# A change to a kernel

A Trainium2 kernel in raw Bass. Each change is traced through the code before it is run; then its result is given, and at the end why.

## The inputs

From the reference program:

~~~python
kernel_name = 'mk_adaln_attn_ffn_d1_seqx_r4_05c4d5'
~~~

The reference program's inputs, by name, type and shape:

~~~text
x: float32 [2, 1024, 256]
cond_1024: float32 [2, 256]
L0_cond_gate_w: float32 [768, 4]
L0_cond_gate_b: float32 [4]
L0_cond_time_w: float32 [256, 8]
L0_cond_time_b: float32 [8]
L0_cond_ew1: float32 [4, 256, 1024]
L0_cond_eb1: float32 [4, 1024]
L0_cond_ew2: float32 [4, 1024, 256]
L0_cond_eb2: float32 [4, 256]
L0_cond_sw1: float32 [256, 1024]
L0_cond_sb1: float32 [1024]
L0_cond_sw2: float32 [1024, 256]
L0_cond_sb2: float32 [256]
L0_attn_w_qkv: float32 [768, 256]
L0_attn_w_proj: float32 [256, 256]
L0_cond2_conv_b: float32 [256]
L0_cond2_Wp: float32 [256, 128]
L0_cond2_bp: float32 [128]
L0_cond2_Ws: float32 [256, 64]
L0_cond2_bs: float32 [64]
L0_cond2_A_log: float32 [64]
L0_cond2_dt_log: float32 [64]
L0_cond2_Wo: float32 [64, 256]
L0_cond2_bo: float32 [256]
L0_ffn_Wr: float32 [256, 8]
L0_ffn_br: float32 [8]
L0_ffn_W1: float32 [8, 256, 1024]
L0_ffn_W2: float32 [8, 1024, 256]
~~~

## The kernel

This version passes the check below. Parts that the changes do not touch are left out, as marked.

~~~python
from contextlib import ExitStack
import concourse.bass as bass
from concourse import mybir
F32 = mybir.dt.float32
F32R = mybir.dt.float32r
BF16 = mybir.dt.bfloat16
I32 = mybir.dt.int32
ALU = mybir.AluOpType
ACT = mybir.ActivationFunctionType
AX = mybir.AxisListType.X
P = 128
NB, L, C = 2, 1024, 256
CK = C // P
T = NB * L
LT = L // P
TT = T // P
FF = 1024
FC = FF // P
NE, TOPK = 4, 2
STEPS = NB * (1 + TOPK)
QUADS = STEPS * FC // 4
QB = QUADS // NB
H, D = 16, 16
HG = 4
GROUPS = NB * H // HG
# ... lines 26 to 32 stand in the diff
REGION = [(0, L3), (L3, 2 * L3), (2 * L3, L)]
CUTS = [[(max(a, 512 * t) - 512 * t, min(z, 512 * t + 512) - 512 * t, r)
         for r, (a, z) in enumerate(REGION) if max(a, 512 * t) < min(z, 512 * t + 512)] for t in range(2)]
Q_PART = (0, 0, 1)
K_PART = (0, 1, 0)
TERMS = len(Q_PART)
LANE = 64
STACKED = TERMS * D
LOADS = 2 * TERMS
UNITS = HG * LT
QK_AT = [(1, 15), (1, 23), (2, 15), (2, 23)]
VALUES_AFTER = [5, 6] + [2 * v + 4 for v in range(2, LT + LT)]
FIRST_VALUES_AFTER = [7, 8, 9, 10] + [2 * v + 4 for v in range(4, LT + LT)]
TURN_AFTER = [3, 4]
EARLY = 7
RMS_EPS = 1.1920928955078125e-07
NORM_EPS = 1e-12
def layer_kernel(nc, a, out):
    with ExitStack() as ctx:
        def sem(name):
            return ctx.enter_context(nc.semaphore(name))
        base = -(-nc.sbuf_base // 64) * 64
        ARENA = 204 * 1024
        ctx.enter_context(nc.sbuf_tensor("arena", [P, ARENA // 4], F32))
        cursor = [base]
        def sb(name, shape, dt, at=None):
            size = 1
            for s in shape[1:]:
                size *= s
            size *= 2 if dt == BF16 else 4
            if at is None:
                at = cursor
            off = at[0]
            at[0] = off + -(-size // 32) * 32
            assert at[0] <= base + ARENA, (name, at[0] - base - ARENA)
            return nc.alloc_sbuf_tensor_at(name, shape, dt, offset=off)
# ... lines 69 to 80 left out
        eb2_col = sb("eb2_col", [P, CK, NE], F32)
        sb2_col = sb("sb2_col", [P, CK], F32)
        b1_col = sb("b1_col", [P, STEPS * FC], F32)
        convb_col = sb("convb_col", [P, CK], F32)
        bp_b = sb("bp_b", [P, 1], F32)
        bp_c = sb("bp_c", [P, 1], F32)
        bs_col = sb("bs_col", [P, 1], F32)
        wp_sb = sb("wp_sb", [P, CK, 2 * N], F32)
        ws_sb = sb("ws_sb", [P, CK, N], F32)
        wo_sb = sb("wo_sb", [P, C], F32)
        bo_col = sb("bo_col", [P, CK], F32)
        bo_at = cursor[0]
        bo_wide = sb("bo_wide", [P, CK, P], F32)
        bo_high = sb("bo_high", [2, C], F32R, [bo_at])
        bo_part = sb("bo_part", [2, C], F32, [bo_at])
        bo_row = sb("bo_row", [2, C], F32)
        bo_split = sb("bo_split", [2, C], F32R)
        ones_r = sb("ones_r", [2, P], F32R)
        wowr = sb("wowr", [P, NB, RE], F32)
        blr_row = sb("blr_row", [P, RE], F32)
        wr_sb = sb("wr_sb", [P, CK, RE], F32)
# ... lines 102 to 107 stand in the diff
        iota_start = sb("iota_start", [P, TW + 1], F32)
        iota_lane = sb("iota_lane", [P, P], F32)
        iota_tile = sb("iota_tile", [P, TILES], F32)
        pick_row = sb("pick_row", [NB, NB, P], F32)
        piece_sum = sb("piece_sum", [P, CK, NB, 4], F32)
        region_w = sb("region_w", [P, 5, CK, NE], F32)
        sil = sb("sil", [P, 3, CK, NB], F32)
        gs = sb("gs", [NB, 12, 8], F32)
        gsc = sb("gsc", [NB, 12], F32)
        picked = sb("picked", [P, NB, 8], F32)
        scale_col = sb("scale_col", [P, QUADS, 3], F32)
        eb2w = sb("eb2w", [P, CK, NB, NE], F32)
        bias_col = sb("bias_col", [P, CK, NB, 3], F32)
        expert_i = sb("expert_i", [1, NB, TOPK], I32)
        decay = sb("decay", [P, 7], F32)
        route = sb("route", [P, TT, RE], F32)
        prob = sb("prob", [P, TT], F32)
        v_inv2 = sb("v_inv2", [P, TT, H], F32)
        token_s = sb("token_s", [P, TILES], I32)
        act_warm = sb("act_warm", [1, 1], F32)
        prob_s = sb("prob_s", [P, TILES], F32)
        tile_i = sb("tile_i", [P, TILES], I32)
        stage = cursor[0]
        at = [stage]
# ... lines 132 to 155 left out
        at = [x_at[0]]
        parts = [sb(f"parts_{i}", [P, 2, L], F32R, at) for i in range(2)]
        assert at[0] <= x_at[1]
        at = [y_at]
# ... lines 160 to 166 left out
        at = [after_x]
# ... lines 168 to 175 left out
        at = [wq_at]
        y_r = sb("y_r", [P, LT, HG], F32, at)
        y_d = sb("y_d", [P, LT, HG], F32, at)
        ctx_tm = sb("ctx_tm", [P, TT, C], F32, at)
        ctxT = [sb(f"ctxT_{i}", [P, 2, CK, P], F32, at) for i in range(2)]
        after_b = at[0]
        WE = 16384
        top = base + ARENA - RE * WE
        w_all = sb("w_all", [P, RE, CK * FF + FC * C], F32, [top])
        spare = (base + ARENA - after_b) // WE
        at = [stage]
        x2T = sb("x2T", [P, CK, T], F32, at)
        convT = sb("convT", [P, CK, T], F32, at)
        woT = sb("woT", [P, CK, P], F32, [at[0]])
        lane_hot = sb("lane_hot", [P, TT, P], F32R, at)
        tile_hot = sb("tile_hot", [P, TT, 3, TW], F32R, at)
        under_route = -(-(at[0] - top) // WE)
        x3_tm = sb("x3_tm", [P, TT, C], F32, [stage + 16384])
        at = [split_at + 16384]
        gate_b = sb("gate_b", [P, L], F32, at)
        gate_e = sb("gate_e", [P, L], F32, at)
        gate_c = sb("gate_c", [P, L], F32, at)
# ... lines 198 to 205 stand in the diff
        sl = sb("sl", [P, TT], F32, at)
        past = sb("past", [P, TT, TW + 1], F32, at)
        in_tile = sb("in_tile", [P, TT, TW], F32, at)
        tile_of = sb("tile_of", [P, TT], F32, at)
# ... lines 210 to 217 stand in the diff
        x2s = [sb(f"x2s_{i}", [P, C], F32, at) for i in range(2)]
        xsT_hi = [sb(f"xsT_hi{i}", [P, CK, P], F32R, at) for i in range(2)]
        xsT_lo = [sb(f"xsT_lo{i}", [P, CK, P], F32R, at) for i in range(2)]
        fh = [sb(f"fh_{i}", [P, FF], F32, at) for i in range(2)]
        w1b_at = at[0] - 4 * FF
        fhT_hi = sb("fhT_hi", [P, FC, P], F32R, at)
        fhT_lo = sb("fhT_lo", [P, FC, P], F32R, at)
        fo = [sb(f"fo_{i}", [P, C], F32, at) for i in range(2)]
        assert at[0] <= top
        at = [w1b_at]
        w1b_hi = sb("w1b_hi", [P, 2, CK * 512], F32R, at)
        w1b_lo = sb("w1b_lo", [P, 2, CK * 512], F32R, at)
        assert at[0] <= top
        psum = ctx.enter_context(nc.psum_tensor("psum", [P, 8, 512], F32))
        def bank(i):
            return psum[:, i, :]
        def setup_bank(m):
            return bank((4, 5, 6, 7, 3, 0, 1, 2, 2, 3, 0, 1)[m])
        def qkv_bank(i):
# ... lines 237 to 244 stand in the diff
        x3_d = nc.dram_tensor("x3_d", [T, C], F32).ap()
        x2_d = nc.dram_tensor("x2_d", [T, C], F32).ap()
        x3_rows = x3_d.rearrange("(b n i p) c -> n p b i c", b=NB, n=2, p=P)
        out_rows = out.rearrange("b l c -> (b l) c")
        x_first = sem("x_first")
        x_in = [sem(f"x_in{b}") for b in range(NB)]
        const_in = sem("const_in")
        wproj_in = sem("wproj_in")
        b1_in = sem("b1_in")
        bias_in = sem("bias_in")
        late_in = sem("late_in")
        consts_made = sem("consts_made")
        ones_made = sem("ones_made")
        pool_step = sem("pool_step")
        setup_filled = sem("setup_filled")
        hi_out = sem("hi_out")
        lo_out = sem("lo_out")
        gate_read = sem("gate_read")
        gate_logits = sem("gate_logits")
        gate_exp = sem("gate_exp")
# ... lines 265 to 320 left out
        neg_abs = sem("neg_abs")
        soft_log = sem("soft_log")
        soft_exp = sem("soft_exp")
        tanh_done = sem("tanh_done")
        state_out = sem("state_out")
        wo_turned = sem("wo_turned")
        wo_out = sem("wo_out")
        wowr_made = sem("wowr_made")
        wowr_out = sem("wowr_out")
        wowr_base = sem("wowr_base")
        bo_ready = sem("bo_ready")
        bo_spread = sem("bo_spread")
        x3_made = sem("x3_made")
        x3_out = sem("x3_out")
        logits_made = sem("logits_made")
        logits_out = sem("logits_out")
        route_done = sem("route_done")
        onehot_done = sem("onehot_done")
        ranks_made = sem("ranks_made")
        rstep = sem("rstep")
# ... lines 341 to 346 stand in the diff
        xs_in = [sem(f"xs_in{i}") for i in range(2)]
        xs_turned = sem("xs_turned")
        x_hi_out = sem("x_hi_out")
        x_lo_out = sem("x_lo_out")
        w1_hi = sem("w1_hi")
        w1_split = sem("w1_split")
        w1_used = sem("w1_used")
        w2_hi = sem("w2_hi")
        w2_split = sem("w2_split")
        w2_used = sem("w2_used")
        fh_out = sem("fh_out")
        fh_turned = sem("fh_turned")
        fhT_hi_out = sem("fhT_hi_out")
        fhT_lo_out = sem("fhT_lo_out")
        fo_out = sem("fo_out")
        x2_stored = sem("x2_stored")
        rows_base = sem("rows_base")
        x2s_in = [sem(f"x2s_in{i}") for i in range(2)]
        out_stored = [sem(f"out_stored{i}") for i in range(2)]
        def wide(ap, axis, n):
            v = ap.unsqueeze(axis)
            shape = list(v.shape)
            shape[axis] = n
            return v.to_broadcast(shape)
        def after(eng, s, value):
            if not isinstance(value, int) or value > 0:
# ... lines 373 to 396 left out
        def steps(eng, step):
            for s in range(RE - 2):
                step(s, s % 2, s // 2)
            with eng.Fori((RE - 2) // 2, (TILES - 3) // 2) as m:
                step(2 * m, 0, m)
                step(2 * m + 1, 1, m)
            for s in range(TILES - 3, TILES - 1):
                step(s, s % 2, s // 2)
        def is_tile(s):
            return not isinstance(s, int) or 0 <= s < TILES
# ... lines 407 to 420 left out
        def _(sp):
            def load_x(i0, i1, done):
                sp.dma_start(x_tm[:, i0:i1, :], a["x"].rearrange("b (i p) c -> p (b i) c", p=P)[:, i0:i1, :])\
                    .then_inc(done, 16)
            chosen = {}
            def load_pair(s, i, k):
                n = 4 * s + 2 * i + k
                after(sp, w_split, 2 * n - 2)
# ... lines 429 to 435 left out
                sp.dma_start(raw1[k][:], w1.rearrange("(k p) f -> p k f", p=P)[:, :, bass.ds(f0, 2 * P)])\
                    .then_inc(raw_in[k], 16)
                sp.dma_start(raw2[k][:], w2.rearrange("(f p) c -> p f c", p=P)[:, bass.ds(f0 // P, 2), :])\
                    .then_inc(raw_in[k], 16)
            def store_parts(b, k):
                u = 4 * b + k
                sp.wait_ge(part_lo, 2 * u + 2 if b == 0 else 8 + k + 1)
                sp.dma_start(parts_d[b, k].rearrange("s p n -> p s n"), parts[u % 2][:].bitcast(F32))\
# ... lines 444 to 449 left out
            sp.dma_start(qkv_raw[:], a["w_qkv"].rearrange("(r p) c -> p r c", p=P)).then_inc(wproj_in, 16)
            sp.dma_start(proj_raw[:], a["w_proj"].rearrange("(r p) c -> p r c", p=P)).then_inc(wproj_in, 16)
            for k in range(2):
                load_pair(0, 1, k)
            for dst, src in ((eb2_col[:, 0, :], a["eb2"][:, 0:P].rearrange("e p -> p e")),
                             (eb2_col[:, 1, :], a["eb2"][:, P:C].rearrange("e p -> p e")),
                             (sb2_col[:], col(a["sb2"]))):
                sp.dma_start(dst, src, allow_slow_non_contiguous=True).then_inc(bias_in, 16)
            sp.wait_ge(wowr_base, 1)
            for dst, src in late_consts:
                sp.dma_start(dst, src, allow_slow_non_contiguous=True).then_inc(late_in, 16)
            def choose(s):
                if s % 3:
                    b, k = s // 3, s % 3 - 1
                    chosen[s] = sp.value_load(expert_i[0:1, b, k:k + 1], min_val=0, max_val=NE - 1)
            def load_b1(s):
                src = a["eb1"][bass.ds(chosen[s], 1), :].rearrange("e f -> (e f)") if s % 3 else a["sb1"]
                sp.dma_start(b1_col[:, s * FC:(s + 1) * FC], col(src),
                             allow_slow_non_contiguous=True).then_inc(b1_in, 16)
            sp.wait_ge(experts_known, 1)
# ... lines 470 to 485 left out
            def load_stacks(g):
# ... lines 487 to 489 left out
                if g == 0:
                    sp.wait_ge(turned, 8)
                elif g >= 2:
                    sp.wait_ge(scored, HG * LT * (g - 1))
                for kk, (stack, order) in enumerate(((q_stack, Q_PART), (k_stack, K_PART))):
                    if g < 2 or hg % 2 == 0:
                        u = 4 * b + cq + 2 * kk
                        sp.wait_ge(parts_out[u % 2], 16 * (u // 2 + 1))
                    for t, s in enumerate(order):
                        src = parts_d[b, cq + 2 * kk, s, r, :].rearrange("(j l d) n -> l d j n", l=2, d=D)
                        for lane in range(2):
                            row = LANE * lane + D * t
                            sp.dma_start(stack[g % 2][row:row + D, :, :].bitcast(F32), src[lane])\
                                .then_inc(stack_in[g % 2], 16)
            def load_expert(e):
                at_e = w_all[:, RE - 1 - e, :]
                sp.dma_start(at_e[:, 0:CK * FF].rearrange("p (k f) -> p k f", k=CK),
                             a["W1"][e].rearrange("(k p) f -> p k f", p=P)).then_inc(expert_in[e], 16)
                sp.dma_start(at_e[:, CK * FF:].rearrange("p (f c) -> p f c", f=FC),
                             a["W2"][e].rearrange("(f p) c -> p f c", p=P)).then_inc(expert_in[e], 16)
            load_stacks(0)
            sp.wait_ge(unit_done, 2 * FC * STEPS)
            for g in range(1, GROUPS):
                load_stacks(g)
                if 2 <= g <= 3:
                    for k in range(2):
                        store_parts(1, 2 * g - 4 + k)
                if g == 3:
                    for e in range(spare):
                        load_expert(e)
            for b in range(NB):
                sp.wait_ge(x2_done, (b + 1) * LT // 2)
                sp.dma_start(x2_d[b * L:(b + 1) * L, :].rearrange("(i p) c -> p i c", p=P),
                             x_tm[:, b * LT:(b + 1) * LT, :]).then_inc(x2_stored, 16)
            sp.wait_ge(proj_made, TT // 2)
            sp.wait_ge(ctxT_out, TT // 2)
            for e in range(spare, RE - under_route):
# ... lines 527 to 533 stand in the diff
            for e in range(RE - under_route, RE):
                load_expert(e)
            sp.wait_ge(x2_stored, 16 * NB)
            for i in range(2):
                sp.wait_ge(out_stored[i], 16 * ((TILES + 1 - i) // 2))
        @block.gpsimd
        def _(pool):
            steps = [0]
            def link(ins):
                steps[0] += 1
                ins.then_inc(pool_step, 1)
# ... lines 545 to 556 stand in the diff
            pool.iota(iota_e[:], pattern=[[1, RE]], base=0, channel_multiplier=0,
                      allow_small_or_imprecise_dtypes=True)
            pool.iota(iota_tok[:], pattern=[[P, TT]], base=0, channel_multiplier=0,
                      allow_small_or_imprecise_dtypes=True)
            pool.iota(iota_start[:], pattern=[[P, TW + 1]], base=0, channel_multiplier=0,
# ... lines 562 to 568 stand in the diff
            def split_quad(q):
                for k in range(4):
                    u = 4 * q + k
                    pair, j = k // 2, k % 2
                    if j == 0:
                        pool.wait_ge(raw_in[pair], 32 * (q + 1))
                    after(pool, unit_done, 2 * u - 6)
                    pool.sem_inc(pool_passed, 1)
                    r1, r2 = raw1[pair][:, :, j * P:(j + 1) * P], raw2[pair][:, j, :]
                    pool.tensor_copy(w1h[k][:], r1)
                    pool.tensor_copy(w2h[k][:], r2).then_inc(w_part, 1)
                    pool.wait_ge(w_part, u + 1)
                    pool.tensor_tensor(w1l[k][:], r1, w1h[k][:].bitcast(F32), ALU.subtract).then_inc(w1_ready, 1)
                    pool.tensor_tensor(w2l[k][:], r2, w2h[k][:].bitcast(F32), ALU.subtract)\
                        .then_inc(w_split, 1)
            split_quad(0)
            with pool.Fori(1, QUADS) as q:
                split_quad(q)
            pool.wait_ge(unit_done, 2 * FC * STEPS)
            for i in range(2):
                pool.memset(v_ones[i][:, :, :, D:VW], 0.0).then_inc(v_base, 1)
# ... lines 590 to 610 left out
            pool.tensor_copy(ones_r[:], ones[0:2, :])
# ... lines 612 to 616 left out
            pool.tensor_tensor(bo_split[:], bo_row[:], bo_part[:], ALU.subtract).then_inc(bo_ready, 1)
            pool.wait_ge(bo_ready, 3)
            pool.tensor_copy(bo_wide[:], wide(bo_col[:], 2, P)).then_inc(bo_spread, 1)
# ... lines 620 to 624 left out
            pool.wait_ge(tokens_known, 1)
            pool.wait_ge(x2_stored, 16 * NB)
            pool.wait_ge(x3_stored, 16 * 2 * NB)
            def gather(dst, src, s, done):
                pool.indirect_dma_start(out=dst, out_offset=None, in_=src[:, :],
                                        in_offset=bass.IndirectOffsetOnAxis(ap=token_s[:, s:s + 1], axis=0),
                                        bounds_check=T - 1, oob_is_err=False).then_inc(done, 16)
# ... lines 632 to 641 left out
            for s in range(TILES):
                if s + 1 < TILES:
                    load_x2(s + 1)
                if s + 3 < TILES:
                    load_x3(s + 3)
                pool.wait_ge(fo_out, s + 1)
                pool.indirect_dma_start(out=out_rows,
                                        out_offset=bass.IndirectOffsetOnAxis(ap=token_s[:, s:s + 1], axis=0),
                                        in_=fo[s % 2][:], in_offset=None,
                                        bounds_check=T - 1, oob_is_err=False).then_inc(out_stored[s % 2], 16)
        @block.scalar
        def _(act):
            act.dma_start(b1_col[:, 0:FC], col(a["sb1"]), allow_slow_non_contiguous=True).then_inc(b1_in, 16)
            for dst, src in ((cond_col[:, 0, :], a["cond"][:, 0:P].rearrange("b p -> p b")),
# ... lines 656 to 660 left out
                act.dma_start(dst, src, allow_slow_non_contiguous=True).then_inc(const_in, 16)
            def hi_parts(m):
                act.wait_ge(setup_filled, m + 1)
                src = setup_bank(m)
                if m < 8:
                    b, c, t = m // 4, m % 2, m // 2 % 2
                    for n, (x0, x1, r) in enumerate(CUTS[t]):
                        ins = act.activation(x_hi[b][:, c, 512 * t + x0:512 * t + x1], src[:, x0:x1], ACT.Copy,
# ... lines 669 to 671 left out
                if m < 10:
                    dst = wq_h[:, m - 8, 0:512]
                else:
                    src = src.rearrange("p (k r) -> p k r", k=CK)
                    dst = wq_h[:, :, 512:768] if m == 10 else projT[:]
                act.copy(dst, src).then_inc(hi_out, 1)
# ... lines 678 to 706 left out
            def exp_unit(g, u):
# ... lines 708 to 712 left out
                act.activation(pexp[mt % 2][:, 2 * j:2 * j + 2, 512 * h:512 * h + 512],
                               psum[:, 2 * r:2 * r + 2, :], ACT.Exp, scale=D ** -0.5)\
# ... lines 715 to 829 left out
            def gelu_tile(s, i):
                act.wait_ge(w1_used, 2 * s + 2)
                after(act, fh_turned, s - 1)
                act.activation(fh[i][:].rearrange("p (h n) -> p h n", h=2),
                               psum[:, 2 * i:2 * i + 2, :], ACT.Gelu).then_inc(fh_out, 1)
            def w1_hi_parts(s, e):
                if isinstance(s, int) and s < RE:
                    act.wait_ge(expert_in[s], 32)
                for h in range(2):
                    if not isinstance(s, int) or s > 2:
# ... lines 840 to 842 left out
                    act.copy(split_quarter(w1b_hi if isinstance(s, int) and s == 1 else w_hi, h), quarter(e, h))\
# ... lines 844 to 871 left out
            act.activation(act_warm[:], ones[0:1, 0:1], ACT.Gelu)
# ... lines 873 to 881 left out
        def _(dve):
            def chain(s):
                n = [0]
                def link(ins):
                    n[0] += 1
                    ins.then_inc(s, 1)
                    dve.wait_ge(s, n[0])
                return link
            def stt(out, in0, scalar, in1, op0, op1):
                return dve.scalar_tensor_tensor(out=out, in0=in0, scalar=scalar, in1=in1, op0=op0, op1=op1)
            def lo_part(m):
                dve.wait_ge(hi_out, m + 1)
                src = setup_bank(m)
                if m < 8:
                    c = slice(512 * (m // 2 % 2), 512 * (m // 2 % 2) + 512)
                    dst, hi = x_lo[m // 4][:, m % 2, c], x_hi[m // 4][:, m % 2, c]
                elif m < 10:
                    dst, hi = wq_l[:, m - 8, 0:512], wq_h[:, m - 8, 0:512]
                else:
                    src = src.rearrange("p (k r) -> p k r", k=CK)
                    dst, hi = wq_l[:, :, 512:768], wq_h[:, :, 512:768]
                dve.tensor_tensor(dst, src, hi.bitcast(F32), ALU.subtract).then_inc(lo_out, 1)
# ... lines 904 to 913 left out
            def region_weights():
                dve.wait_ge(const_in, 16 * CONSTS)
                link(dve.tensor_scalar(region_w[:, 3], by_group[:, 0], 1.0 / L, None, ALU.mult))
                link(stt(region_w[:, 0], by_group[:, 1], 1.0 / (L - L3), region_w[:, 3], ALU.mult, ALU.add))
                link(stt(region_w[:, 1], by_group[:, 2], 1.0 / (L - L3), region_w[:, 3], ALU.mult, ALU.add))
                stt(region_w[:, 2], by_group[:, 2], 1.0 / (L - L3), region_w[:, 0], ALU.mult, ALU.add)\
# ... lines 920 to 927 left out
            def gate_shift():
# ... lines 929 to 933 left out
                dve.tensor_scalar(gs[:, 5, 0:NE], gs[:, 0, 0:NE], gsc[:, 0:1], None, ALU.subtract)\
# ... lines 935 to 940 left out
            def gate_top(k):
                left = gs[:, 7 if k == 0 else 10, 0:NE]
                link(dve.tensor_reduce(gsc[:, 3 + k:4 + k], left, AX, ALU.max))
                link(dve.tensor_scalar(gs[:, 11, 0:NE], left, gsc[:, 3 + k:4 + k], None, ALU.is_equal))
                link(stt(gs[:, 11, 0:NE], gs[:, 11, 0:NE], -8.0, iota_e[0:NB, 0:NE], ALU.mult, ALU.add))
                link(dve.tensor_reduce(gsc[:, 5 + k:6 + k], gs[:, 11, 0:NE], AX, ALU.min))
                link(dve.tensor_scalar(gs[:, 8 + k, 0:NE], gs[:, 11, 0:NE], gsc[:, 5 + k:6 + k], None,
                                       ALU.is_equal))
                if k == 0:
                    link(stt(gs[:, 10, 0:NE], gs[:, 8, 0:NE], -2.0, left, ALU.mult, ALU.add))
            def gate_row():
# ... lines 952 to 956 left out
                stt(gs[:, 5, 4:8], gs[:, 9, 0:NE], gs[:, 5, 1:2], gs[:, 10, 0:NE], ALU.mult, ALU.add)\
# ... lines 958 to 963 left out
            def gate_scales():
                for q in range(2):
                    for r, left_out in ((0, 2.0), (1, 1.0)):
                        stt(by_pass[:, :, 1:3, q, r], picked[:, :, 2:4], left_out, picked[:, :, 0:2],
                            ALU.not_equal, ALU.mult)
                    dve.tensor_copy(by_pass[:, :, 1:3, q, 2], picked[:, :, 0:2])
            def gate_biases():
                dve.wait_ge(bias_in, 16 * 3)
                link(dve.tensor_tensor(eb2w[:], wide(eb2_col[:], 2, NB), wide(picked[:, :, 4:8], 1, CK), ALU.mult))
# ... lines 973 to 978 left out
                for b in range(NB):
                    ins = dve.tensor_tensor(bias_col[:, :, b, :], bias_col[:, :, b, :], wide(sb2_col[:], 2, 3),
# ... lines 981 to 1010 left out
            def split_quad(q, between=None, turns_from=None, setup=None, units=range(8)):
                for k in units:
# ... lines 1013 to 1023 left out
                    for x0, x1, r in cuts:
                        ins = stt(hl[k % 4][:, x0:x1], hid[k % 4][:, x0:x1], w[r],
                                  hh[k % 4][:, x0:x1].bitcast(F32), ALU.mult, ALU.subtract)
# ... lines 1027 to 1031 left out
            def y_out(b):
                for n in range(4):
# ... lines 1034 to 1036 left out
                    for x0, x1, r in CUTS[t]:
                        ins = stt(y_lo[:, c, 512 * t + x0:512 * t + x1], y[:, x0:x1],
                                  bias_col[:, c, b, r:r + 1],
                                  y_hi[:, c, 512 * t + x0:512 * t + x1].bitcast(F32), ALU.add, ALU.subtract)
# ... lines 1041 to 1065 left out
            def inverse_root():
# ... lines 1067 to 1069 left out
                nlink(dve.tensor_scalar(r[:].bitcast(I32), r[:].bitcast(I32), -1.0, float(0x5f3759df),
# ... lines 1071 to 1076 left out
            def norm(b, n):
# ... lines 1078 to 1082 left out
                dve.tensor_tensor(qk, qk, wide(scale, 3, D), ALU.mult)\
                    .then_inc(normed, 1)
            def second_part(w):
                dve.wait_ge(part_hi, w + 1)
                c = slice(512 * (w % 2), 512 * (w % 2) + 512)
                dve.tensor_tensor(parts[w // 2 % 2][:, 1, c], bank(0 if w % 2 else 2),
                                  parts[w // 2 % 2][:, 0, c].bitcast(F32), ALU.subtract).then_inc(part_lo, 1)
# ... lines 1090 to 1106 left out
            def split_parts(k):
                r = pair(("qk", k, 0))
                src = psum[:, 2 * r:2 * r + 2, :]
# ... lines 1110 to 1112 left out
                plink(dve.tensor_copy(hi, src))
                dve.tensor_tensor(lo, src, hi.bitcast(F32), ALU.subtract).then_inc(part_lo, 1)
# ... lines 1115 to 1119 left out
            def finish_group(b, hg):
                g = (H // HG) * b + hg
                after(dve, ctx_done, g)
                for h in range(2):
# ... lines 1124 to 1128 left out
                    dve.tensor_tensor(y_tm[:, i4], y[:, :, :, 0:D], wide(y_r[:, i4, :], 3, D), ALU.mult)\
# ... lines 1130 to 1140 left out
                dve.tensor_tensor(y_dot[:], v, wide(y_d[:], 3, D), ALU.mult).then_inc(post_step, 1)
                dve.wait_ge(post_step, 6 * g + 6)
                dve.tensor_tensor(ctx_tm[:, bass.ds(b * LT, LT), bass.ds(hg * HG * D, HG * D)].rearrange(
                    "p i (j d) -> p i j d", d=D), y_tm[:], y_dot[:], ALU.subtract).then_inc(ctx_done, 1)
# ... lines 1145 to 1163 left out
            def past_tap(b):
                dve.wait_ge(x2T_out, 4 * b + 4)
                for c in range(CK):
                    s = slice(b * L + 1, (b + 1) * L)
                    ins = stt(convT[:, c, s], x2T[:, c, b * L:(b + 1) * L - 1], cond_col[:, c, 0:1],
# ... lines 1169 to 1186 left out
            for n in range(2):
                c = slice(512 * n, 512 * n + 512)
                dve.wait_ge(seq_made, n + 3)
                link(dve.tensor_scalar(gate_b[:, c], bank(n), bp_b[:, 0:1], None, ALU.add))
                stt(gate_e[:, c], gate_b[:, c], -1.0, gate_b[:, c], ALU.mult, ALU.min).then_inc(neg_abs, 1)
            dve.wait_ge(decay_e, 2)
            link(stt(decay[:, 4:6], decay[:, 0:2], 0.0, decay[:, 2:4], ALU.max, ALU.add))
            link(dve.tensor_tensor(decay[:, 6:7], decay[:, 4:5], decay[:, 5:6], ALU.mult))
            link(dve.tensor_scalar(decay[:, 6:7], decay[:, 6:7], -1.0, 1.0, ALU.mult, ALU.add))
            for n in range(2):
                c = slice(512 * n, 512 * n + 512)
                dve.wait_ge(soft_log, n + 1)
                link(stt(gate_b[:, c], gate_b[:, c], 0.0, gate_e[:, c], ALU.max, ALU.add))
                link(stt(gate_b[:, c], gate_b[:, c], decay[:, 5:6], seq_u[:, c], ALU.mult, ALU.mult))
                link(dve.tensor_tensor_scan(gate_e[:, c], decay[:, 6:7].to_broadcast([P, 512]), gate_b[:, c],
                                            gate_e[:, 511:512] if n else 0.0, ALU.mult, ALU.add))
                dve.wait_ge(tanh_done, n + 1)
                dve.tensor_tensor(seq_u[:, c], gate_e[:, c], gate_c[:, c], ALU.mult).then_inc(state_out, 1)
            link = chain(rstep)
            dve.wait_ge(logits_made, 1)
            dve.tensor_tensor(route[:], bank(7)[:, 0:TT * RE].rearrange("p (i e) -> p i e", e=RE),
                              wide(blr_row[:], 1, TT), ALU.add).then_inc(logits_out, 1)
            dve.wait_ge(route_done, 1)
            link(dve.tensor_reduce(prob[:], route[:], AX, ALU.max))
# ... lines 1211 to 1262 stand in the diff
                if is_tile(s + 2):
                    x_lo_part(s + 2, i)
                    w1_lo_parts(s + 2, e2)
                o_tile(s, i, m)
                w2_lo_part(s + 1, e1, 0)
                h_lo_parts(s + 1)
                w2_lo_part(s + 1, e1, 1)
            def w1_lo_parts(s, e):
                for h in range(2):
                    dve.wait_ge(w1_hi, 2 * s + 1 + h)
                    lo, hi = (w1b_lo, w1b_hi) if isinstance(s, int) and s == 1 else (w_lo, w_hi)
                    dve.tensor_tensor(split_quarter(lo, h), quarter(e, h),
                                      split_quarter(hi, h).bitcast(F32), ALU.subtract).then_inc(w1_split, 1)
            def w2_lo_part(s, e, q):
                dve.wait_ge(w2_hi, 2 * s + 1 + q)
                dve.tensor_tensor(split_quarter(w_lo, 2 + q), quarter(e, 2 + q),
                                  split_quarter(w_hi, 2 + q).bitcast(F32), ALU.subtract).then_inc(w2_split, 1)
            def h_lo_parts(s):
                for h in range(2):
                    dve.wait_ge(fhT_hi_out, 2 * s + 1 + h)
                    f = slice(4 * h, 4 * h + 4)
                    dve.tensor_tensor(fhT_lo[:, f, :].rearrange("p f n -> p (f n)"), bank(4 + h),
                                      fhT_hi[:, f, :].rearrange("p f n -> p (f n)").bitcast(F32),
                                      ALU.subtract).then_inc(fhT_lo_out, 1)
            def x_lo_part(s, i):
                dve.wait_ge(x_hi_out, s + 1)
                dve.tensor_tensor(xsT_lo[i][:].rearrange("p k n -> p (k n)"), bank(6)[:, 0:C],
                                  xsT_hi[i][:].rearrange("p k n -> p (k n)").bitcast(F32), ALU.subtract)\
                    .then_inc(x_lo_out, 1)
            def o_tile(s, i, m):
# ... lines 1293 to 1295 left out
                stt(fo[i][:], bank(7)[:, 0:C], prob_s[:, bass.ds(s, 1)], x2s[i][:], ALU.mult, ALU.add)\
# ... lines 1297 to 1306 left out
            o_tile(TILES - 1, 0, TILES // 2)
        @block.tensor
        def _(pe):
            pe.wait_ge(ones_made, 1)
            for n in range(4):
                pe.matmul(bank(7), ones[:], wide(ones[:], 1, 4), start=(n == 0), stop=(n == 3))
            pe.wait_ge(consts_made, 1)
            def fill(m):
                for n in range(4):
                    if m < 8:
                        c, i = m % 2, 4 * (m // 2) + n
                        src = x_tm[:, i, c * P:(c + 1) * P]
                    elif m < 10:
                        src = qkv_raw[:, n, (m - 8) * P:(m - 7) * P]
                    else:
                        c, r = n // 2, n % 2
                        src = (qkv_raw[:, 4 + r, :] if m == 10 else proj_raw[:, r, :])[:, c * P:(c + 1) * P]
                    ins = pe.transpose(setup_bank(m)[:, n * P:(n + 1) * P], src, ident[:])
# ... lines 1325 to 1344 left out
            def setup0(k):
# ... lines 1346 to 1351 left out
                if k < 4:
                    if k == 0:
                        pe.wait_ge(x_in[1], 16)
                    fill(4 + k)
# ... lines 1356 to 1359 left out
            def setup1(k):
# ... lines 1361 to 1368 left out
                elif 3 <= k <= 6:
                    if k == 3:
                        pe.wait_ge(wproj_in, 32)
                    fill(5 + k)
            for m in range(4):
# ... lines 1374 to 1377 left out
                fill(m)
# ... lines 1379 to 1430 left out
            def turn(g, h):
                pe.wait_ge(yT_out, 2 * g + h + 1)
                for i in range(LT // 2):
                    ins = pe.transpose(psum[:, 6 + h, i * P:(i + 1) * P],
                                       yT[:, 512 * h + i * P:512 * h + (i + 1) * P], ident[:])
                ins.then_inc(y_turned, 1)
            def turn_b(k, r):
                pe.wait_ge(normed, 8)
                for i in range(LT):
                    ins = pe.transpose(psum[:, 2 * r + i // 4, (i % 4) * P:(i % 4 + 1) * P],
# ... lines 1441 to 1453 left out
            def scores(g, u, r):
                i, mt, h, j = g % 2, u // HG, u % HG // 2, u % 2
                for lane in range(2):
                    rows = slice(LANE * lane, LANE * lane + STACKED)
                    ins = pe.matmul(psum[:, 2 * r + lane, :], k_stack[i][rows, j, mt * P:(mt + 1) * P],
                                    q_stack[i][rows, j, 512 * h:512 * h + 512], start=True, stop=True)
                ins.then_inc(scored, 1)
            def values(g, v):
# ... lines 1462 to 1467 left out
                for j in range(HG):
                    ins = pe.matmul(psum[VW * j:VW * j + VW, 6 + h, :], v_ones[i][:, mt, j, :],
# ... lines 1470 to 1598 left out
            for k, w, src in ((1, ws_sb[:], x2T), (0, wp_sb[:, :, 0:N], convT), (2, wp_sb[:, :, N:2 * N], convT)):
# ... lines 1600 to 1602 left out
                for n in range(2):
                    for c in range(CK):
                        for b in range(NB):
                            s = slice(b * L + 512 * n, b * L + 512 * n + 512)
                            ins = pe.matmul(psum[half[b], 2 * k + n, :], w[:, c, :], src[:, c, s],
# ... lines 1608 to 1610 left out
            bo_twice = wide(bo_split[:], 1, 2)
# ... lines 1612 to 1615 left out
            def make_x3(u):
                for n in range(2):
                    for b in range(NB):
                        i = 2 * u + n
                        ins = pe.matmul(bank(x3_bank(2 * u + b))[:, n * C:(n + 1) * C],
                                        seq_u[half[b], i * P:(i + 1) * P], wo_sb[half[b], :],
                                        start=False, stop=(n == 1))
                ins.then_inc(x3_made, 1)
            pe.wait_ge(bo_ready, 3)
            pe.wait_ge(neg_abs, 2)
            for u in range(3):
                if u == 2:
                    pe.wait_ge(tanh_done, 2)
                bias_x3(u)
            logits = bank(7)[:, 0:TT * RE].rearrange("p (b i e) -> p i b e", b=NB, e=RE)
            for n in range(2):
                pe.wait_ge(state_out, n + 1)
                for i in range(4 * n, 4 * n + 4):
                    ins = pe.matmul(logits[:, i], seq_u[:, i * P:(i + 1) * P], wowr[:], start=True, stop=True)
            ins.then_inc(logits_made, 1)
            make_x3(0)
# ... lines 1637 to 1645 stand in the diff
            bias_x3(3)
            make_x3(3)
            keep_warm(8)
            pe.wait_ge(x3_out, TT // 2)
# ... lines 1650 to 1658 stand in the diff
                for c in range(CK):
                    ins = pe.transpose(bank(6)[:, c * P:(c + 1) * P], xs[i][:, c * P:(c + 1) * P], ident[:])
                ins.then_inc(xs_turned, 1)
            def half_up(s, i, h):
                pe.wait_ge(w1_split, 2 * s + h + 1)
                hi, lo = (w1b_hi, w1b_lo) if isinstance(s, int) and s == 1 else (w_hi, w_lo)
                for c in range(CK):
                    w = slice(512 * c, 512 * c + 512)
                    ins = three(psum[:, 2 * i + h, :], (xsT_hi[i][:, c, :], xsT_lo[i][:, c, :]),
                                (hi[:, h, w], lo[:, h, w]), c == 0, c == CK - 1)
                ins.then_inc(w1_used, 1)
            def expert_up(s, i):
                pe.wait_ge(x_lo_out, s + 1)
                after(pe, fh_out, s - 1)
                for h in range(2):
# ... lines 1674 to 1679 stand in the diff
                                       fh[i][:, f * P:(f + 1) * P], ident[:])
                ins.then_inc(fh_turned, 1)
            def expert_down(s, i):
                after(pe, fo_out, s)
                for q in range(2):
                    pe.wait_ge(fhT_lo_out, 2 * s + q + 1)
                    pe.wait_ge(w2_split, 2 * s + q + 1)
                    for f in range(4 * q, 4 * q + 4):
                        w = slice((f % 4) * C, (f % 4 + 1) * C)
                        ins = three(bank(7)[:, 0:C], (fhT_hi[:, f, :], fhT_lo[:, f, :]),
                                    (w_hi[:, 2 + q, w], w_lo[:, 2 + q, w]), f == 0, f == FC - 1)
                    ins.then_inc(w2_used, 1)
            def tile(s, i, n, up=True, turn=True):
                turn_h(s, i)
                if up:
                    expert_up(s + 1, 1 - i)
                if turn:
                    turn_x(s + 2, i, n)
                expert_down(s, i)
            keep_warm(5)
            turn_x(0, 0, 1)
# ... lines 1701 to 1708 left out
            with pe.Fori(0, (TILES - 3) // 2) as m:
                tile(2 * m + 1, 1, m + 2)
                tile(2 * m + 2, 0, m + 3)
            tile(TILES - 2, 1, 0, turn=False)
            tile(TILES - 1, 0, 0, up=False, turn=False)
# ... lines 1714 to 1735 left out
~~~

## The check

Each version is built for the chip and then run in the instruction-level simulator with its race detector on. The run must end, and the outputs must be finite and agree with the reference within bounds. A version can fail by a data race, a semaphore race, a deadlock, NaN or inf, wrong values, a read of memory that it has not written, or a refusal by the build. The simulator fills memory that was never written with NaN and refuses most reads of bytes that still belong to an earlier tile.

## Change 1, to the kernel above

~~~diff
--- before.py
+++ after.py
@@ -26,7 +26,6 @@
 VW = 32
 N = 64
 RE = 8
-NO_TOKEN = 2.0 * T
 TILES = (T - RE) // P + RE
 TW = TILES + TILES % 2
 L3 = L // 3
@@ -102,6 +101,7 @@
         br_row = sb("br_row", [P, RE], F32)
         tri = sb("tri", [P, P], F32)
         ones = sb("ones", [P, P], F32)
+        scan_keep = sb("scan_keep", [P, RE, TT], F32)
         iota_e = sb("iota_e", [P, RE], F32)
         iota_tok = sb("iota_tok", [P, TT], F32)
         token1 = sb("token1", [P, TT], F32)
@@ -198,8 +198,10 @@
         seq_u = sb("seq_u", [P, L], F32, at)
         at = [split_at + 16384]
         rt = [sb(f"rt_{i}", [P, TT, RE], F32, at) for i in range(9)]
-        onehot = rt[2]
+        onehot = sb("onehot", [P, RE, TT], F32, at)
+        onehot_of = onehot[:].rearrange("p e i -> p i e")
         rk = [sb(f"rk_{i}", [P, RE, TT], F32, at) for i in range(2)]
+        seen = sb("seen", [P, RE, TT], F32, at)
         re = [sb(f"re_{i}", [P, RE], F32, at) for i in range(4)]
         tl = sb("tl", [P, TILES, RE], F32, at)
         tf = sb("tf", [P, TILES], F32, at)
@@ -210,8 +212,6 @@
         lane = sb("lane", [P, TT], F32, at)
         prob_hi = sb("prob_hi", [P, TT], F32R, at)
         prob_lo = sb("prob_lo", [P, TT], F32, at)
-        no_token = sb("no_token", [P, TILES], F32, at)
-        token_f = sb("token_f", [P, TILES], F32, at)
         assert at[0] <= split_at + 16384 + 3 * 4 * L
         at = [stage]
         xs = [sb(f"xs_{i}", [P, C], F32, at) for i in range(2)]
@@ -237,8 +237,8 @@
             return 2 + 2 * (i % 2)
         def x2_bank(w):
             return bank((2, 3, 6, 7)[w % 4])
-        rank_within = psum[:, 7, TT * RE:2 * TT * RE]
-        rank_total = psum[:, 7, 2 * TT * RE:3 * TT * RE]
+        rank_all = psum[:, 7, TT * RE:2 * TT * RE]
+        count_all = psum[:, 7, 2 * TT * RE:2 * TT * RE + RE]
         def x3_bank(w):
             return (0, 1, 2, 3, 4, 5, 0, 1)[w]
         parts_d = nc.dram_tensor("parts_d", [NB, 4, 2, P, L], F32).ap()
@@ -341,6 +341,9 @@
         slots_done = sem("slots_done")
         lanes_made = sem("lanes_made")
         tokens_made = sem("tokens_made")
+        probs_hot = sem("probs_hot")
+        probs_made = sem("probs_made")
+        probs_known = sem("probs_known")
         tokens_known = sem("tokens_known")
         x3_stored = sem("x3_stored")
         expert_in = [sem(f"expert_in{e}") for e in range(RE)]
@@ -527,7 +530,7 @@
                 if e == 4:
                     sp.wait_ge(x3_stored, 16 * 2 * NB)
                 load_expert(e)
-            sp.wait_ge(tokens_known, 1)
+            sp.wait_ge(probs_known, 1)
             for i in range(2):
                 sp.wait_ge(xs_in[i], 16)
             sp.wait_ge(x2s_in[0], 16)
@@ -545,12 +548,14 @@
                 pool.wait_ge(pool_step, steps[0])
             pool.memset(ones[:], 1.0).then_inc(ones_made, 1)
             pool.memset(ident[:], 0.0)
-            pool.memset(tri[:], 1.0)
+            pool.memset(tri[:], 0.0)
+            pool.memset(scan_keep[:], 1.0)
             pool.memset(wowr[:], 0.0).then_inc(wowr_base, 1)
             link(pool.memset(pick_row[:], 0.0))
             pool.affine_select(out=ident[:], in_=ident[:], compare_op=ALU.not_equal, fill=1.0, base=0,
                                pattern=[[-1, P]], channel_multiplier=1)
-            pool.affine_select(out=tri[:], in_=tri[:], compare_op=ALU.is_gt, fill=0.0, base=0,
+            pool.memset(scan_keep[:, :, 0:1], 0.0)
+            pool.affine_select(out=tri[:], in_=tri[:], compare_op=ALU.is_gt, fill=-1.0, base=0,
                                pattern=[[1, P]], channel_multiplier=-1)
             pool.affine_select(out=pick_row[:], in_=pick_row[:], compare_op=ALU.not_equal, fill=1.0, base=0,
                                pattern=[[-1, NB], [0, P]], channel_multiplier=1)
@@ -562,7 +567,7 @@
                       allow_small_or_imprecise_dtypes=True)
             pool.iota(iota_lane[:], pattern=[[1, P]], base=0, channel_multiplier=0,
                       allow_small_or_imprecise_dtypes=True)
-            pool.iota(token1[:], pattern=[[P, TT]], base=1, channel_multiplier=1,
+            pool.iota(token1[:], pattern=[[P, TT]], base=-T, channel_multiplier=1,
                       allow_small_or_imprecise_dtypes=True)
             pool.iota(iota_tile[:], pattern=[[1, TILES]], base=0, channel_multiplier=0,
                       allow_small_or_imprecise_dtypes=True).then_inc(consts_made, 1)
@@ -1211,52 +1216,43 @@
             link(dve.tensor_tensor(rt[0][:], route[:], wide(prob[:], 2, RE), ALU.is_equal))
             link(stt(rt[1][:], rt[0][:], -float(RE), wide(iota_e[:], 1, TT), ALU.mult, ALU.add))
             link(dve.tensor_reduce(sl[:], rt[1][:], AX, ALU.min))
-            stt(onehot[:], wide(iota_e[:], 1, TT), -float(RE), wide(sl[:], 2, RE), ALU.add, ALU.is_equal)\
+            link(stt(onehot_of, wide(iota_e[:], 1, TT), -float(RE), wide(sl[:], 2, RE), ALU.add, ALU.is_equal))
+            dve.tensor_tensor_scan(seen[:].rearrange("p e i -> p (e i)"), scan_keep[:].rearrange("p e i -> p (e i)"),
+                                   onehot[:].rearrange("p e i -> p (e i)"), 0.0, ALU.mult, ALU.add)\
                 .then_inc(onehot_done, 1)
             link(dve.tensor_copy(prob_hi[:], prob[:]))
             link(dve.tensor_tensor(prob_lo[:], prob[:], prob_hi[:].bitcast(F32), ALU.subtract))
             dve.wait_ge(ranks_made, 1)
-            within = rank_within.rearrange("p (i e) -> p i e", e=RE)
-            link(dve.tensor_copy(rt[3][:].rearrange("p i e -> p (i e)"), rank_total))
-            total, k, step = rt[3], 3, 1
-            while step < TT:
-                src, dst = rt[k], rt[k + 1]
-                dve.tensor_copy(dst[:, 0:step, :], src[:, 0:step, :])
-                link(dve.tensor_tensor(dst[:, step:, :], src[:, step:, :], src[:, 0:TT - step, :], ALU.add))
-                k, step = k + 1, 2 * step
-            running = rt[k]
-            link(dve.tensor_tensor(rt[0][:], running[:], total[:], ALU.subtract))
-            link(dve.tensor_tensor(rt[1][:], within, rt[0][:], ALU.add))
-            link(dve.tensor_tensor(rk[0][:], wide(running[:, TT - 1, :], 2, TT), wide(iota_tok[:], 1, RE),
+            link(dve.tensor_tensor(rk[0][:], wide(count_all, 2, TT), wide(iota_tok[:], 1, RE),
                                    ALU.is_gt))
             link(dve.tensor_reduce(re[0][:], rk[0][:], AX, ALU.add))
             link(dve.tensor_scalar(re[1][:], re[0][:], 1.0, None, ALU.max))
             link(dve.tensor_tensor_scan(re[2][:], ones[:, 0:RE], re[1][:], 0.0, ALU.mult, ALU.add))
             link(dve.tensor_tensor(re[3][:], re[2][:], re[1][:], ALU.subtract))
-            link(stt(rt[8][:], wide(re[3][:], 1, TT), float(P), rt[1][:], ALU.mult, ALU.add))
-            link(dve.tensor_tensor(rt[0][:], rt[8][:], onehot[:], ALU.mult))
+            link(stt(rt[8][:], wide(re[3][:], 1, TT), float(P), rank_all.rearrange("p (e i) -> p i e", e=RE),
+                     ALU.mult, ALU.add))
+            link(dve.tensor_tensor(rt[0][:], rt[8][:], onehot_of, ALU.mult))
             link(dve.tensor_reduce(sl[:], rt[0][:], AX, ALU.add))
             link(dve.tensor_tensor(past[:], wide(sl[:], 2, TW + 1), wide(iota_start[:], 1, TT), ALU.is_ge))
             dve.tensor_reduce(tile_of[:], past[:, :, 1:TW], AX, ALU.add)
             link(dve.tensor_tensor(in_tile[:], past[:, :, 0:TW], past[:, :, 1:], ALU.subtract))
             link(stt(lane[:], tile_of[:], -float(P), sl[:], ALU.mult, ALU.add))
             dve.tensor_tensor(tile_hot[:, :, 0, :], in_tile[:], wide(token1[:], 2, TW), ALU.mult)
-            dve.tensor_tensor(tile_hot[:, :, 1, :], in_tile[:], wide(prob_hi[:].bitcast(F32), 2, TW), ALU.mult)
-            dve.tensor_tensor(tile_hot[:, :, 2, :], in_tile[:], wide(prob_lo[:], 2, TW), ALU.mult)
             for n in range(2):
                 i8 = slice(8 * n, 8 * n + 8)
                 dve.tensor_tensor(lane_hot[:, i8, :], wide(lane[:, i8], 2, P), wide(iota_lane[:], 1, 8),
                                   ALU.is_equal).then_inc(lanes_made, 1)
+            dve.tensor_tensor(tile_hot[:, :, 1, :], in_tile[:], wide(prob_hi[:].bitcast(F32), 2, TW), ALU.mult)
+            dve.tensor_tensor(tile_hot[:, :, 2, :], in_tile[:], wide(prob_lo[:], 2, TW), ALU.mult).then_inc(probs_hot, 1)
             link(dve.tensor_tensor(tl[:], wide(iota_tile[:], 2, RE), wide(re[2][:], 1, TILES), ALU.is_ge))
             link(dve.tensor_reduce(tf[:], tl[:], AX, ALU.add))
             link(dve.tensor_scalar(tf[:], tf[:], float(RE - 1), None, ALU.min))
             dve.tensor_scalar(tile_i[:], tf[:], -1.0, float(RE - 1), ALU.mult, ALU.add).then_inc(slots_done, 1)
             dve.wait_ge(tokens_made, 1)
-            link(dve.tensor_scalar(no_token[:], bank(2)[:, 0:TILES], 0.0, NO_TOKEN, ALU.is_equal, ALU.mult))
-            link(stt(token_f[:], bank(2)[:, 0:TILES], -1.0, no_token[:], ALU.add, ALU.add))
-            dve.tensor_copy(token_s[:], token_f[:]).then_inc(tokens_known, 1)
-            link(dve.tensor_copy(prob_s[:], bank(2)[:, 2 * TW:2 * TW + TILES]))
-            link(dve.tensor_tensor(prob_s[:], bank(2)[:, TW:TW + TILES], prob_s[:], ALU.add))
+            dve.tensor_scalar(token_s[:], bank(2)[:, 0:TILES], float(T), None, ALU.add).then_inc(tokens_known, 1)
+            dve.wait_ge(probs_made, 1)
+            link(dve.tensor_copy(prob_s[:], bank(5)[:, TW:TW + TILES]))
+            dve.tensor_tensor(prob_s[:], bank(5)[:, 0:TILES], prob_s[:], ALU.add).then_inc(probs_known, 1)
             def dve_step(s, i, m):
                 e1 = place_of_expert(dve, s + 1)
                 e2 = place_of_expert(dve, s + 2)
@@ -1637,9 +1633,10 @@
             make_x3(1)
             def rank():
                 pe.wait_ge(onehot_done, 1)
-                flat = onehot[:].rearrange("p i e -> p (i e)")
-                pe.matmul(rank_within, tri[:], flat, start=True, stop=True)
-                pe.matmul(rank_total, ones[:], flat, start=True, stop=True).then_inc(ranks_made, 1)
+                pe.matmul(count_all, ones[:], seen[:, :, TT - 1], start=True, stop=True)
+                pe.matmul(rank_all, tri[:], onehot[:].rearrange("p e i -> p (e i)"), start=True, stop=False)
+                pe.matmul(rank_all, ones[:], seen[:].rearrange("p e i -> p (e i)"), start=False, stop=True)\
+                    .then_inc(ranks_made, 1)
             rank()
             make_x3(2)
             pe.wait_ge(x3_out, 2)
@@ -1650,9 +1647,14 @@
             for i in range(TT):
                 if i % 8 == 0:
                     pe.wait_ge(lanes_made, i // 8 + 1)
-                ins = pe.matmul(bank(2)[:, 0:3 * TW], lane_hot[:, i, :],
-                                tile_hot[:, i].rearrange("p a s -> p (a s)"), start=(i == 0), stop=(i == TT - 1))
+                ins = pe.matmul(bank(2)[:, 0:TW], lane_hot[:, i, :], tile_hot[:, i, 0, :],
+                                start=(i == 0), stop=(i == TT - 1))
             ins.then_inc(tokens_made, 1)
+            pe.wait_ge(probs_hot, 1)
+            for i in range(TT):
+                ins = pe.matmul(bank(5)[:, 0:2 * TW], lane_hot[:, i, :],
+                                tile_hot[:, i, 1:3].rearrange("p a s -> p (a s)"), start=(i == 0), stop=(i == TT - 1))
+            ins.then_inc(probs_made, 1)
             def turn_x(s, i, n):
                 pe.wait_ge(xs_in[i], 16 * n)
                 after(pe, x_lo_out, s)
@@ -1674,6 +1676,8 @@
                     half_up(s, i, h)
             def turn_h(s, i):
                 pe.wait_ge(fh_out, s + 1)
+                if isinstance(s, int) and s == 0:
+                    pe.wait_ge(probs_known, 1)
                 after(pe, fhT_lo_out, 2 * s)
                 for f in range(FC):
                     ins = pe.transpose(psum[:, 4 + f // 4, (f % 4) * P:(f % 4 + 1) * P],
~~~

### Trace

1. The hunks, in order.
 - `NO_TOKEN` goes.
 - `scan_keep` [P,8,16] is added to the constants.
 - `onehot` becomes its own [P,RE,TT] buffer with view `onehot_of`, `seen` is added, and `no_token` and `token_f` go.
 - `rank_all` takes bank 7 columns 128..255 and `count_all` takes columns 256..263.
 - Semaphores `probs_hot`, `probs_made` and `probs_known` are new.
 - SP waits `probs_known` before the last experts.
 - Pool builds `tri` as 0/-1, builds `scan_keep`, and starts `token1` at -T.
 - DVE replaces the log-step prefix sum by one scan and splits the token and probability work.
 - PE `rank()` runs three matmuls. The token matmul goes to bank 2 (24 columns) and the probability matmul to bank 5 (48 columns).
 - `turn_h(0)` waits `probs_known`.

2. Space of the routing region. The limit is 3*4*1024 = 12288 bytes from `split_at + 16384`. In bytes: rt 4608, onehot 512, rk 1024, seen 512, re 128, tl 736, tf 96, sl 64, past 1600, in_tile 1536, tile_of, lane, prob_hi and prob_lo 64 each. The sum is 11072, so the assert holds with 1216 to spare.

3. Space of the constants. `scan_keep` adds 512 bytes and moves `stage`. Buffers before `stage` are partly left out, so neither the total nor `spare` and `under_route` can be formed. From `stage`, xs, x2s, xsT_hi and xsT_lo take 8192, fh 8192, fhT 8192 and fo 2048, which is 26624. w1b ends at 12288+16384 = 28672. `lane_hot` begins at 32768, so these tile buffers do not touch the one-hots that PE still reads.

4. Do the new places of `onehot` and `seen` collide with the gates? They lie at offsets 4608 and 6144, inside `gate_e` (4096..8191). The last reader of `gate_e` is the product that increments `state_out`. PE waits `state_out` 2 before `logits_made`, and DVE waits `logits_made` before any routing. The order is closed.

5. Pool constants. `memset(scan_keep, 1.0)` precedes `link(pool.memset(pick_row))`, whose wait stands before `memset(scan_keep[:, :, 0:1], 0.0)`. Each core rewrites only its own partitions. `tri` is cleared before the same wait, then the select keeps 0 where j - p > 0 and fills -1 elsewhere. `consts_made` comes from a later Pool instruction, and PE waits it before transposing. PE feeds the setup chain that DVE consumes long before routing.

6. Scan. `state = keep*state + onehot` over (e i), with keep = 0 at i = 0. For e = 0, i = 0 the state is onehot[0,0]. At flat index 16 (e = 1, i = 0) it restarts, and at i = 15 it holds the expert's count in that lane. The writer of `onehot` is linked, so its wait stands before the scan reads. `onehot_done` sits on the scan, so PE sees both buffers.

7. Rank value. At output lane j the `tri` matmul gives minus the count of lanes p >= j in tile i. The `ones` matmul on `seen` adds all tokens in tiles 0..i. The sum is earlier tiles plus lanes p < j, the exclusive rank the old code formed. Lane 0 of tile 0 gives 0, and lane 127 of tile 15 gives every earlier token. `count_all` sums `seen[:, :, 15]`, the expert's total, as `running[:, TT - 1]` did.

8. Written bits in bank 7. `count_all` is a complete single matmul. Then `rank_all` with `start=True` clears the bank's bits but not its data, as the Trainium skill's PSUM page states. It sets columns 128..255, and the `start=False` matmul adds there. No printed matmul stands between. The logits were already copied to `route`. Are the counts still intact when read? Only bits were cleared, so yes.

9. Reads of ranks. DVE waits `ranks_made`, which is on the last of the three matmuls. `wide(count_all, 2, TT)` is [P,8,16], matching `wide(iota_tok, 1, RE)`, and `rank_all` viewed as p i e is [P,16,8]. Each instruction has only one PSUM tensor input.

10. Token number. `token1` is -2048 + 128i + p, that is -2048..-1, with magnitudes no larger than the old 1..2048. Adding 2048 gives 0..2047. An empty slot sums to 0 and becomes 2048, which exceeds `bounds_check=T - 1` and is skipped like the old 4095. The int32 output goes to SBUF, so it is legal.

11. Concurrent `tile_hot`. PE reads plane 0 (`tile_hot[:, i, 0, :]`) after `lanes_made`, while DVE writes planes 1 and 2. The rows are 24 floats each, disjoint for every i. Plane 0 is written before the `lanes_made` increments. The later planes reach PE through `probs_hot`, on the second of the two writes. `in_tile` and `prob_hi` carry their own links.

12. Bank 5. Its earlier tenant is x3 part 5, and PE waits `x3_out` TT//2 = 8 for all eight parts. DVE reads it after `probs_made`. The next printed PE writer is `turn_h(0)` in banks 4 and 5, now behind `probs_known`. `expert_up` writes banks 0..3 and `turn_x` bank 6. Which bank `keep_warm(5)` writes is left out.

13. Bank 2. DVE's only read increments `tokens_known`. `expert_up(1)` writes bank 2 next and needs `x_lo_out` 2, a DVE increment issued after that read and after `probs_known`.

14. `prob_s` lost its final link. Does `o_tile(0)` read it with no wait? PE's `turn_h(0)` waits `probs_known`, then transposes feed `fh_turned`. DVE's `h_lo_parts(0)` waits `fhT_hi_out` and feeds `expert_down(0)`, whose bank 7 result `o_tile` consumes. A real chain runs back from the write. The exact wait in `o_tile` is left out, but the path through `fhT_hi_out` closes it. The first `prob_s` copy is still linked before the add.

15. Deadlock. PE gives `tokens_made`, then waits `probs_hot`, which DVE issued before waiting `tokens_made`. DVE then waits `probs_made`, which needs nothing later. The first gathers wait for `tokens_known` and the stores, not for `probs_known`. PE's wait in `turn_h(0)` comes after DVE is free to finish. No cycle appears.

16. SP. The last experts may cover `lane_hot` and `tile_hot`. `probs_known` follows both matmul groups, so moving the wait from `tokens_known` is exactly what the longer lifetime needs.

17. Weighing. No printed line yields a fault. What stays open is the 512-byte shift and the bank of `keep_warm`. The riskiest new access is DVE's read of bank 5 against tile 0's transposes, closed by `pe.wait_ge(probs_known, 1)`. The forecast is a pass.

Verdict before the run: it passes the check (chance of passing: 82 in 100).

### Result

The version passed the check. It also gave the right result on a Trainium2 chip.

## Why change 1 passed

A near version failed with a data race:

~~~text
RaceCondition: Single-core race (core 0)
WRITE(w_all_176) without proper synchronization with prior op READ(tile_hot_181) which is PE instruction #2770, but this WRITE is only synchronized with PE instructions through #2754. The current op is SDMA packets on HWDGE queue of SP (qSPDynamicHW) engines 0,1,2,3,4,5,6,7,8,9,10,11,12,13,14,15 (#198 on engine 0).
Prior Instruction I-8301 :  PE Matmult out=[dt.float32@psum_set+2560:[[4096, 128], [1, 48]]] in=[dt.float32r@tile_hot_181_set+1104:[[1152, 128], [1, 48]], dt.float32r@lane_hot_180_set+1920:[[2048, 128], [1, 128]]] start_tensor_calc=False stop_tensor_calc=True tile_size=(128, 128) tile_position=(0, 0)  update:S[probs_made]++1
[cut]
~~~

From that version to this one:

~~~diff
--- before.py
+++ after.py
@@ -531,5 +531,5 @@
                     sp.wait_ge(x3_stored, 16 * 2 * NB)
                 load_expert(e)
-            sp.wait_ge(tokens_known, 1)
+            sp.wait_ge(probs_known, 1)
             for i in range(2):
                 sp.wait_ge(xs_in[i], 16)
~~~

The deciding place is the lifetime of `tile_hot`. `load_expert` fills `w_all`, whose low slots share bytes with the one-hots; the count `under_route` exists for that overlap. Before the change one group of 16 matmuls ended all reads, and `tokens_made`, then `tokens_known`, covered it. The change adds a second group that reads planes 1 and 2 of `tile_hot` and ends in `probs_made`.

In this version SP runs `sp.wait_ge(probs_known, 1)` before `for e in range(RE - under_route, RE)`. `probs_known` is raised by the DVE add issued after `dve.wait_ge(probs_made, 1)`, so all reads are over.

The near version kept `tokens_known`. Its message names the pair: the WRITE of `w_all_176` on SP's queue against the READ of `tile_hot_181` by PE #2770, a matmul into bank 5 (2560 = 5 × 512) that increments `probs_made`. The offset 1104 = 15 × 72 + 24 is the last tile's plane 1. The write was ordered only through #2754, 16 instructions earlier, which is the last token matmul. The other waits there, on `xs_in` and `x2s_in`, do not cover the second group.

The rule comes from the message and the code: an overwrite must be ordered after the last reader. The other new reads are closed too: `probs_known` guards bank 5 before `turn_h(0)`, and `onehot_done` follows the scan.

The trace in hindsight. The forecast was right. Step 16 decided it: it saw that the last experts may cover `tile_hot` and that the moved wait matches the longer lifetime, which the near version's race confirms. Step 17 ranked bank 5 as riskiest instead; no run removes that wait, so that ranking is not run. Steps 3, 12, 13 and 14 leaned on left-out lines: the full space total, the bank of `keep_warm`, the calls of `x_lo_part`, and the wait in `o_tile`. The pass in the simulator settles the space and build doubts and shows no race there; on the chip it shows only a right result.

To carry over. When a change splits one group of reads in two and the second group ends later, look for every wait that licensed an overwrite of those bytes, DMA loads into aliased buffers included, and check that it now follows the second group's completion.
